# A change to a kernel

A Trainium2 kernel in raw Bass. Each change is traced through the code before it is run; then its result is given, and at the end why.

## The inputs

From the reference program:

~~~python
kernel_name = 'mk_xattn_ffn_d2_seqx_r4_84d180'
~~~

The reference program's inputs, by name, type and shape:

~~~text
x: float32 [2, 1024, 256]
ctx_1024: float32 [2, 154, 256]
mask_Bx1xSxS2_ik1: int32 [2, 1, 1024, 154]
L0_xattn_Wq: float32 [256, 256]
L0_xattn_Wk: float32 [256, 256]
L0_xattn_Wv: float32 [256, 256]
L0_ffn_w1: float32 [1024, 256]
L0_ffn_b1: float32 [1024]
L0_ffn_w2: float32 [256, 1024]
L0_ffn_b2: float32 [256]
L1_xattn_wq: float32 [256, 256]
L1_xattn_wk: float32 [256, 256]
L1_xattn_wv: float32 [256, 256]
L1_xattn_wo: float32 [256, 256]
L1_xattn_bq: float32 [256]
L1_xattn_bk: float32 [256]
L1_xattn_bv: float32 [256]
L1_xattn_bo: float32 [256]
L1_ffn_w1: float32 [1024, 256]
L1_ffn_b1: float32 [1024]
L1_ffn_w2: float32 [256, 1024]
L1_ffn_b2: float32 [256]
~~~

## The kernel

This version passes the check below. Parts that the changes do not touch are left out, as marked.

~~~python
from contextlib import ExitStack
import concourse.bass as bass
from concourse import mybir
ALU = mybir.AluOpType
ACT = mybir.ActivationFunctionType
AX_X = mybir.AxisListType.X
F32 = mybir.dt.float32
F32R = mybir.dt.float32r
BF16 = mybir.dt.bfloat16
F16 = mybir.dt.float16
F8 = mybir.dt.float8e4
I32 = mybir.dt.int32
U8 = mybir.dt.uint8
P = 128
B, S, D = 2, 1024, 256
NK = 154
KA = P
KR = NK - KA
H, HD = 16, 16
F = 1024
DC = D // P
FC = F // P
TB = 512
NBLK = B * S // TB
BPB = S // TB
TPB = TB // P
TPS = S // P
NT = B * S // P
HG = 4
QD = P // HG
NG = H // HG
GF = HG * HD
UNITS = 10
MD = 2
PACT = 5
LN_EPS = 1e-5
Q_EPS = 1e-8
RN = 1.5 * 2.0 ** 23
SHIFT = 17.0
CAP = 1.1128637547917594e36
def layers_kernel(nc, x, ctxT, maskT, ident, groupsel, wq0, wk0T, wv0T, w1_0, b1_0, w2_0, b2_0,
                  wq1T, wk1T, wv1T, wo1T, bq1, bk1, bv1, bo1, w1_1T, b1_1, w2_1T, b2_1, out):
    with ExitStack() as ctx:
        def sb(name, shape, dt=F32):
            return ctx.enter_context(nc.sbuf_tensor(name, shape, dt))
        def rounded_view(name, shape):
            with nc.sbuf_tensor(name, shape, F32R) as view:
                return view
        credits = {"pe": [], "act": [], "dve": [], "pool": [], "sp": []}
        credit_of = {}
        def sem(name):
            return ctx.enter_context(nc.semaphore(name))
        def ring(engine, name, n=1):
            s = sem(name)
            credits[engine].append((s, n))
            credit_of[name] = n
            return s
        def done(s, n):
            return n + credit_of.get(s.name, 0)
        def give_credits(eng, engine):
            for s, n in credits[engine]:
                eng.sem_inc(s, n)
        ps = ctx.enter_context(nc.psum_tensor("ps", [P, 8, 512], F32))
        x_sb = sb("x_sb", [P, NT, D])
# ... lines 65 to 79 left out
        mraw = big[:, 4096:8192].bitcast(I32).rearrange("p (k t) -> p k t", k=2)
        w2e = big[:, 8192:10240].rearrange("p (m d) -> p m d", m=FC)
        xn1 = big[:, 10240:14336].rearrange("p (t d) -> p t d", t=NT)
# ... lines 83 to 126 left out
        rstd = sb("rstd", [P, NT])
        nmr = sb("nmr", [P, NT])
# ... lines 129 to 153 left out
        mask = sb("mask", [P, 2, B * S], U8)
# ... lines 155 to 160 left out
        d_k0, d_q0, d_f0, d_mask, d_l1, d_f1, stored = (
            sem(n) for n in ("d_k0", "d_q0", "d_f0", "d_mask", "d_l1", "d_f1", "stored"))
# ... lines 163 to 168 left out
        k_zero, k_ctxr, k_mm, k_hi, k_lo, k_pad, v_mm, v_ev, m_ok, e_w2, e_b2, e_hi, e_lo, wq_hi, wq_lo = (
            sem(n) for n in ("k_zero", "k_ctxr", "k_mm", "k_hi", "k_lo", "k_pad", "v_mm", "v_ev", "m_ok", "e_w2", "e_b2",
                             "e_hi", "e_lo", "wq_hi", "wq_lo"))
        class Norm:
            def __init__(self, n, copier):
                self.stats, self.mv = ring("dve", f"ln{n}_stats"), ring("dve", f"ln{n}_mv")
                self.nmean = ring("pool", f"ln{n}_nmean")
                self.var, self.rstd, self.nmr, self.xn = (sem(f"ln{n}_{s}") for s in ("var", "rstd", "nmr", "xn"))
                self.T = ring("pe", f"ln{n}_T", TPB)
                self.xnT = ring(copier, f"ln{n}_xnT", 2)
                self.xnTl = ring("dve", f"ln{n}_xnTl", 2)
        LN = [Norm(n, "act") for n in range(4)]
# ... lines 181 to 191 left out
        t_qk, t_pv, t_OT, t_aT, t_op = (ring("pe", "t_" + n, c) for n, c in
                                        (("qk", UNITS), ("pv", NG), ("OT", TPB), ("aT", TPB), ("op", TPB)))
        t_exp, t_oT, t_aTe = ring("act", "t_exp", 2), ring("act", "t_oT", 2), sem("t_aTe")
        t_msk, t_rden = sem("t_msk"), sem("t_rden")
        t_attn, t_x3 = ring("dve", "t_attn", 1), ring("dve", "t_x3", 1)
# ... lines 197 to 199 left out
        def held(eng):
            eng.sem_inc(passed, 1)
        def last_unit(g):
            return UNITS // 2 * (g // 2) + 2 * (g % 2) + 2
        def prep_bank(blk, first):
            return first if isinstance(blk, int) and blk == 0 else 6
        def tiles(blk, j=0, n=1):
            return bass.ds(TPB * blk + j, n)
        def in_steps(eng, stages, early={}, chore=None):
            def step(s, r):
                for stage, lag in stages:
                    t = s - lag
                    if not isinstance(t, int) or 0 <= t < NT:
                        stage(t, (r - lag) % TPB)
            for s in range(2 * TPB):
                step(s, s % TPB)
                if s in early:
                    early[s]()
            with eng.Fori(2, NBLK) as i:
                for r in range(TPB):
                    step(TPB * i + r, r)
                    if chore:
                        chore(i - 2, r)
            for s in range(NT, NT + 7):
                step(s, s % TPB)
        def norm_tile_stats(dve, ln, src, t, j):
            dve.wait_ge(ln.mv, done(ln.mv, t - j))
            held(dve)
            nc.vector.bn_stats(st[:, j, :], src[:, bass.ds(t, 1), :]).then_inc(ln.stats, 1)
        def norm_block_stats(dve, ln, blk):
            dve.wait_ge(ln.nmean, done(ln.nmean, blk))
            dve.wait_ge(ln.stats, done(ln.stats, TPB * blk + TPB))
            held(dve)
            for j in range(TPB):
                nc.vector.bn_aggr(mv[:, j, :], st[:, j, :]).then_inc(ln.mv, 1)
            dve.wait_ge(ln.mv, done(ln.mv, TPB * blk + TPB))
            nc.vector.tensor_scalar(ve[:, tiles(blk, 0, TPB)], mv[:, :, 1], LN_EPS, None, ALU.add).then_inc(ln.var, 1)
        def norm_rstd(pool, ln, blk):
            sl = tiles(blk, 0, TPB)
            pool.wait_ge(ln.var, blk + 1)
            nc.gpsimd.tensor_tensor(rstd[:, sl], ve[:, sl], mhalf[:], ALU.pow).then_inc(ln.rstd, 1)
            nc.gpsimd.tensor_tensor(nmean[:, sl], mv[:, :, 0], minus[:], ALU.mult).then_inc(ln.nmean, 1)
            pool.wait_ge(ln.rstd, blk + 1)
            pool.wait_ge(ln.nmean, done(ln.nmean, blk + 1))
            nc.gpsimd.tensor_tensor(nmr[:, sl], nmean[:, sl], rstd[:, sl], ALU.mult).then_inc(ln.nmr, 1)
        def norm_apply(act, ln, src, t, j):
            act.wait_ge(ln.T, done(ln.T, t + 1 - TPB))
            nc.scalar.activation(stage[:, j, :], src[:, bass.ds(t, 1), :], ACT.Identity, bias=nmr[:, bass.ds(t, 1)],
                                 scale=rstd[:, bass.ds(t, 1)]).then_inc(ln.xn, 1)
        def norm_turn(pe, ln, t, j, first=0):
            pe.wait_ge(ln.xn, t + 1)
            pe.wait_ge(ln.xnT, done(ln.xnT, t - 1))
            if ln is LN[2] or ln is LN[3]:
                pe.wait_ge(ln.xnTl, done(ln.xnTl, t - 1))
            for c in range(DC):
                last = nc.tensor.transpose(ps[:, first + j % 2, c * P:(c + 1) * P], stage[:, j, c * P:(c + 1) * P], idf[:])
            last.then_inc(ln.T, 1)
        def turned(j, first=0):
            return ps[:, first + j % 2, 0:DC * P].rearrange("p (c t) -> p c t", c=DC)
        block = ctx.enter_context(nc.Block())
        @block.sync
        def _(sp):
            chunks = "(c p) n -> p c n"
            def row(v):
                return v.rearrange("(a d) -> a d", a=1).partition_broadcast(P)
            def load_x(blk):
                sp.dma_start(x_sb[:, TPB * blk:TPB * (blk + 1), :],
                             x[TB * blk:TB * (blk + 1), :].rearrange("(t p) d -> p t d", p=P)).then_inc(d_x[blk], 16)
# ... lines 268 to 279 left out
            sp.dma_start(b2row[:], row(b2_0)).then_inc(d_f0, 16)
            sp.dma_start(mraw[:, 0, :], maskT[0:KA, :]).then_inc(d_mask, 16)
            sp.wait_ge(raw_zero, 1)
            for j in range(HG):
                sp.dma_start(mraw[QD * j:QD * j + KR, 1, :], maskT[KA:NK, :]).then_inc(d_mask, 16)
            sp.dma_start(w2e, w2_1T.rearrange("(m p) d -> p m d", p=P)).then_inc(d_f1, 16)
            for w, s in ((wk1_sb, wk1T), (wv1_sb, wv1T), (wq1_sb, wq1T), (wo1_sb, wo1T)):
# ... lines 287 to 295 left out
            with sp.Fori(0, NBLK) as blk:
                sp.wait_ge(f_y, done(f_y, TPB * blk + TPB))
                sp.dma_start(out_v[:, tiles(blk, 0, TPB), :], x3[:, tiles(blk, 0, TPB), :]).then_inc(stored, 16)
            sp.wait_ge(stored, 16 * NBLK)
        @block.tensor
        def _(pe):
            mm = nc.tensor.matmul
            give_credits(pe, "pe")
            def bank(k, n, m=P):
                return ps[0:m, k, 0:n]
# ... lines 306 to 326 left out
            def turn0(t, j):
                norm_turn(pe, LN[0], t, j)
            def alpha(t, j):
                pe.wait_ge(LN[0].xnT, done(LN[0].xnT, t + 1))
                pe.wait_ge(a_prob, done(a_prob, t - 1))
                for k in range(DC):
                    last = mm(bank(2 + j % 2, NK), xnT[:, k, j * P:(j + 1) * P], g0[:, k, bass.ds(NK * (t // TPS), NK)],
                              start=(k == 0), stop=(k == DC - 1))
                last.then_inc(a_alpha, 1)
            def prob_turn(t, j):
                pe.wait_ge(a_prob, done(a_prob, t + 1))
                pe.wait_ge(a_probT, done(a_probT, t - 1))
                nc.tensor.transpose(ps[:, 4 + j % 2, 0:P], probs[:, j, 0:KA], idf[:])
                nc.tensor.transpose(ps[0:KR, 4 + j % 2, P:2 * P], probs[:, j, KA:NK], idf[:]).then_inc(a_PT, 1)
            def values0(t, j):
                pe.wait_ge(a_probT, done(a_probT, t + 1))
                pe.wait_ge(a_x1, done(a_x1, t - 1))
                b = bass.ds(t // TPS, 1)
                mm(bank(6 + j % 2, D), probT[:, j, 0, :], v0a[:, b, :], start=True, stop=False)
                mm(bank(6 + j % 2, D), probT[0:KR, j, 1, :], v0r[0:KR, b, :], start=False, stop=True).then_inc(a_AV, 1)
# ... lines 347 to 356 left out
            def values_projection(b):
                for k in range(DC):
                    mm(bank(6 + b, D), ctx_sb[:, k, b * NK:b * NK + KA], wv1_sb[:, k, :], start=(k == 0),
                       stop=(k == DC - 1))
                for k in range(DC):
                    last = mm(ps[:, 6 + b, D:2 * D], ctxr[:, b, k, :, :].rearrange("p h q -> p (h q)"), wv1_sb[:, k, :],
                              start=(k == 0), stop=(k == DC - 1))
                last.then_inc(v_mm, 1)
            def spread_max(n, at):
                pe.wait_ge(s_col, n)
                nc.tensor.transpose(ps[0:1, at, 0:P], sc[:, 0:1], idf[:]).then_inc(g_T, 1)
                pe.wait_ge(s_max, n)
                mm(ps[:, at, P:P + 1], ones_sb[0:1, :], sc[0:1, 1:2], start=True, stop=True).then_inc(g_bc, 1)
# ... lines 370 to 383 left out
            def input_turn(blk):
                pe.wait_ge(b_xq, blk + 1)
                pe.wait_ge(b_xqT, done(b_xqT, blk - 1))
                o = ps[:, 5 * (blk % 2), :].bitcast(BF16).rearrange("p (c t) -> p c t", c=DC)
                for c in range(DC):
                    for j in range(TPB):
                        last = nc.tensor.transpose(o[:, c, j * P:(j + 1) * P], xq[:, TPB * blk + j, c * P:(c + 1) * P],
                                                   idb[:])
                last.then_inc(b_T, 1)
            def first(pair, ms):
                for m in ms:
                    pe.wait_ge(b_h, done(b_h, FC * pair + m - 1))
                    if m == 0:
                        pe.wait_ge(b_xqT, done(b_xqT, 2 * pair + 2))
                    for h in range(2):
                        t = TB * (2 * pair + h)
                        for k in range(DC):
                            last = mm(bank(1 + 2 * (m % 2) + h, TB), w1qT[:, k, m * P:(m + 1) * P], xqT[:, k, t:t + TB],
                                      start=(k == 0), stop=(k == DC - 1))
                    last.then_inc(b_mm, 1)
# ... lines 404 to 413 left out
            first(1, range(4))
            pe.wait_ge(v_ev, B * (1 + HG))
            for h in range(2):
                o = ps[:, 6 + h, :].bitcast(BF16).rearrange("p (m d) -> p m d", d=D)
# ... lines 418 to 443 left out
            def queries(g, blk):
                pe.wait_ge(q_hi, done(q_hi, NG * blk + g - 1))
                pe.wait_ge(q_lo, done(q_lo, NG * blk + g - 1))
                if g == 0:
                    pe.wait_ge(LN[2].xnTl, done(LN[2].xnTl, TPB * blk + TPB))
                terms = [(w, r, k) for w, r in ((wqh, xnTh), (wqh, xnTl), (wql, xnTh)) for k in range(DC)]
                for n, (w, r, k) in enumerate(terms):
                    last = mm(bank(prep_bank(blk, 2) + g % 2, TB), w[:, k, g * P:(g + 1) * P], r[:, k, :],
                              start=(n == 0), stop=(n == len(terms) - 1))
                last.then_inc(q_mm, 1)
            def scores(u, b, blk):
                half, v = divmod(u, UNITS // 2)
                pe.wait_ge(t_exp, done(t_exp, UNITS * blk + u - 1))
# ... lines 457 to 462 left out
                for h in range(2):
                    if v == 0:
                        g = 2 * half + h
                        ks = [k[:, g, :, :].rearrange("p h q -> p (h q)") for k in (khr, klr)]
                    else:
                        g, head = 2 * half + (v - 1) // 2, 2 * ((v - 1) % 2) + h
                        ks = [k[:, g, head, :] for k in (kha, kla)]
                    for n, k in enumerate(ks):
                        last = mm(bank(2 * (u % 2) + h, TB), k, qs[:, g, :], start=(n == 0), stop=(n == 1))
                last.then_inc(t_qk, 1)
            def values(g, b, blk):
                half, gg = divmod(g, 2)
                u0 = UNITS // 2 * half
# ... lines 476 to 479 left out
                o = 4 + g % 2
                mm(bank(o, TB), vpack[:, b, g, :, :].rearrange("p h q -> p (h q)"), exps[:, u0, gg, :],
                   start=True, stop=False, skip_group_check=True)
                for j in range(HG):
                    last = mm(ps[QD * j:QD * (j + 1), o, :], vhead[:, b, HG * g + j, :],
                              exps[:, u0 + 1 + 2 * gg + j // 2, j % 2, :], start=False, stop=(j == HG - 1),
                              skip_group_check=True, tile_position=(0, QD * j))
                last.then_inc(t_pv, 1)
            def out_turn(j, blk):
                if j == 0:
                    pe.wait_ge(t_oT, done(t_oT, NG * blk + NG))
                    pe.wait_ge(q_lo, done(q_lo, NG * min(blk + 2, NBLK) - 1))
                pe.wait_ge(t_attn, done(t_attn, TPB * blk + j))
                for g in range(NG):
                    last = nc.tensor.transpose(ps[:, 6, g * P:(g + 1) * P], oT[:, g, j * P:(j + 1) * P], idf[:])
                last.then_inc(t_OT, 1)
            def attn_turn(j, blk):
                pe.wait_ge(t_attn, done(t_attn, TPB * blk + j + 1))
                pe.wait_ge(t_x3, done(t_x3, TPB * blk + j))
                if j == 0:
                    pe.wait_ge(q_lo, done(q_lo, NG * min(blk + 2, NBLK)))
                for c in range(DC):
                    last = nc.tensor.transpose(ps[:, 7, c * P:(c + 1) * P], attn[:, j, c * P:(c + 1) * P], idf[:])
                last.then_inc(t_aT, 1)
            def out_proj(j, blk):
                pe.wait_ge(t_aTe, TPB * blk + j + 1)
                for k in range(DC):
                    last = mm(ps[:, 7, D:2 * D], attnT[:, k, j * P:(j + 1) * P], wo1_sb[:, k, :],
                              start=(k == 0), stop=(k == DC - 1))
                last.then_inc(t_op, 1)
            def turn(j, blk):
                if blk == 0 and j == 0:
                    pe.wait_ge(b_h, done(b_h, FC * NBLK // 2))
                if j < 2 and blk > 1:
                    pe.wait_ge(t_attn, done(t_attn, TPB * (blk - 1)))
                    pe.wait_ge(t_x3, done(t_x3, TPB * (blk - 1)))
                norm_turn(pe, LN[2], TPB * blk + j, j, prep_bank(blk, 0))
            def attention(b, blk, first, last):
                for step, n in ((scores, 0), (out_turn, 0), (scores, 1), (out_turn, 1), (attn_turn, 0), (scores, 2),
                                (out_turn, 2), (scores, 3), (out_proj, 0), (attn_turn, 1), (out_turn, 3), (scores, 4),
                                (out_proj, 1), (attn_turn, 2), (scores, 5), (values, 0), (out_proj, 2),
                                (attn_turn, 3), (scores, 6), (out_proj, 3), (turn, 0), (scores, 7), (values, 1),
                                (turn, 1), (scores, 8), (turn, 2), (turn, 3), (scores, 9), (values, 2), (queries, 0),
                                (queries, 1), (values, 3), (queries, 2), (queries, 3)):
                    if step in (scores, values):
                        step(n, b, blk)
                    elif step in (turn, queries):
                        if not last:
                            step(n, blk + 1)
                    elif not first:
                        step(n, blk - 1)
            pe.wait_ge(wq_lo, 1)
            for j in range(TPB):
                turn(j, 0)
            for g in range(NG):
                queries(g, 0)
            second(NBLK - 1)
            for blk in range(NBLK):
                attention(blk // BPB, blk, blk == 0, blk == NBLK - 1)
            def turn3(j, blk):
                norm_turn(pe, LN[3], TPB * blk + j, j)
            def hidden(m, blk):
                pe.wait_ge(f_h8, done(f_h8, FC * blk + m + 1 - 4))
                if m == 0:
                    pe.wait_ge(LN[3].xnTl, done(LN[3].xnTl, TPB * blk + TPB))
                terms = [(w, r, k) for w, r in ((w1eh, 0), (w1eh, 1), (w1el, 0)) for k in range(DC)]
                for n, (w, r, k) in enumerate(terms):
                    last = mm(bank(2 + m % 4, TB), w[:, k, m * P:(m + 1) * P], xn3T[:, r, k, bass.ds(TB * blk, TB)],
                              start=(n == 0), stop=(n == len(terms) - 1))
                last.then_inc(f_mm, 1)
            def output(blk):
                pe.wait_ge(f_h8, done(f_h8, FC * blk + FC))
                for j in range(TPB):
                    pe.wait_ge(f_y16, done(f_y16, TPB * blk + j - 1))
                    held(pe)
                    for m in range(FC):
                        last = mm(bank(6 + j % 2, D), h8[:, blk % 2, m, j * P:(j + 1) * P], w2e8[:, m, :],
                                  start=(m == 0), stop=(m == FC - 1))
                    last.then_inc(f_out, 1)
# ... lines 559 to 561 left out
            for step, n in ((out_turn, 0), (turn3, 0), (turn3, 1), (out_turn, 1), (attn_turn, 0), (turn3, 2), (out_proj, 0),
# ... lines 563 to 568 left out
                else:
                    step(n, 0 if step is hidden else NBLK - 1)
            pe.wait_ge(t_x3, done(t_x3, NT))
            for blk in range(1, NBLK - 1):
                for step, n in ((hidden, 0), (hidden, 1), (hidden, 2), (hidden, 3), (turn3, 0), (turn3, 1), (hidden, 4),
# ... lines 574 to 581 left out
        def _(act):
# ... lines 583 to 590 left out
            def apply0(t, j):
                if j == 0:
                    act.wait_ge(LN[0].nmr, t // TPB + 1)
                norm_apply(act, LN[0], x_sb, t, j)
            def copy0(t, j):
                act.wait_ge(LN[0].T, done(LN[0].T, t + 1))
                act.wait_ge(a_alpha, done(a_alpha, t + 1 - TPB))
                nc.scalar.copy(xnT[:, :, j * P:(j + 1) * P], turned(j)).then_inc(LN[0].xnT, 1)
            def prob(t, j):
                act.wait_ge(a_nmax, t + 1)
                act.wait_ge(a_PT, done(a_PT, t + 1 - TPB))
                nc.scalar.activation(probs[:, j, :], ps[:, 2 + j % 2, 0:NK], ACT.Exp, bias=nmax[:, bass.ds(t, 1)],
                                     accum_out=rsum[:, bass.ds(t, 1)]).then_inc(a_prob, 1)
            def prob_copy(t, j):
                act.wait_ge(a_PT, done(a_PT, t + 1))
                act.wait_ge(a_AV, done(a_AV, t + 1 - TPB))
                nc.scalar.copy(probT[:, j, 0, :], ps[:, 4 + j % 2, 0:P])
                nc.scalar.copy(probT[0:KR, j, 1, :], ps[0:KR, 4 + j % 2, P:2 * P]).then_inc(a_probT, 1)
            def chore(b, r):
                if r == 0:
                    act.wait_ge(w_sc, 1)
                if r < 2:
                    for m in range(2 * r, 2 * r + 2):
                        f = bass.ds(FC // B * b + m, 1)
                        nc.scalar.activation(w1raw[:, f, :], w1raw[:, f, :], ACT.Copy, bias=RN, scale=rw1[:, f]
                                             ).then_inc(w_rn, 1)
                elif r == 2:
                    f = bass.ds(b, 1)
                    nc.scalar.activation(w2raw[:, f, :], w2raw[:, f, :], ACT.Copy, bias=RN, scale=rw2[:, f]
                                         ).then_inc(w_rn, 1)
# ... lines 621 to 624 left out
            for g in range(NG):
                act.wait_ge(k_mm, g + 1)
                nc.scalar.activation(kh[:, g, :].bitcast(F32R), ps[:, g, 0:B * NK], ACT.Identity,
                                     bias=bk1c[:, g:g + 1]).then_inc(k_hi, 1)
            act.wait_ge(LN[1].nmr, NBLK)
            for t in range(NT - TPB, NT):
                nc.scalar.activation(xn1[:, t, :], x_sb[:, t, :], ACT.Identity, bias=nmr[:, t:t + 1],
                                     scale=rstd[:, t:t + 1]).then_inc(LN[1].xn, 1)
            act.wait_ge(w_T, 1)
            nc.scalar.copy(r4[:, 0:1024].bitcast(BF16), ps[:, 4:6, :].bitcast(BF16).rearrange("p c f -> p (c f)")
                           ).then_inc(w_ev, 1)
            act.wait_ge(s_in_ok, 1)
            act.wait_ge(LN[1].xn, NT)
            for blk in range(0, NBLK, 2):
                xb = xn1[:, TPB * blk:TPB * (blk + 1), :]
# ... lines 640 to 652 left out
            with act.Fori(0, NBLK) as blk:
                for m in range(MD, FC):
                    h = hid[:, m, bass.ds(TB * blk, TB)]
                    nc.scalar.activation(h, h, ACT.Copy, bias=RN, scale=sc2[:, m:m + 1]).then_inc(c_rn, 1)
                act.wait_ge(c_mm, done(c_mm, TPB * (blk - 1)))
                for m in range(PACT, FC):
                    act.wait_ge(c_rn, (FC - MD) * blk + m - MD + 1)
                    nc.scalar.activation(hq[:, bass.ds(blk % 2, 1), m, :], hid[:, m, bass.ds(TB * blk, TB)], ACT.Relu,
                                         bias=rn_c[:]).then_inc(c_hqa, 1)
            def query_hi(g, blk):
                act.wait_ge(q_mm, done(q_mm, NG * blk + g + 1))
                act.wait_ge(t_qk, done(t_qk, UNITS * (blk - 1) + last_unit(g) + 1))
                nc.scalar.activation(qs[:, g, :], ps[:, prep_bank(blk, 2) + g % 2, :], ACT.Identity,
                                     bias=bq1c[:, g:g + 1]).then_inc(q_hi, 1)
            def apply(j, blk):
                if j == 0:
                    act.wait_ge(LN[2].nmr, blk + 1)
                norm_apply(act, LN[2], x_sb, TPB * blk + j, j)
            def xn_hi(j, blk):
                act.wait_ge(LN[2].T, done(LN[2].T, TPB * blk + j + 1))
                act.wait_ge(q_mm, done(q_mm, NG * blk))
                nc.scalar.copy(xnTh[:, :, j * P:(j + 1) * P], turned(j, prep_bank(blk, 0))).then_inc(LN[2].xnT, 1)
            def exp(u, blk):
                act.wait_ge(t_qk, done(t_qk, UNITS * blk + u + 1))
                act.wait_ge(t_pv, done(t_pv, NG * (blk - 1) + 2 * (u // (UNITS // 2)) + 2))
                nc.scalar.activation(exps[:, u], ps[:, 2 * (u % 2):2 * (u % 2) + 2, :], ACT.Exp, scale=HD ** -0.5,
                                     bias=shift_c[:]).then_inc(t_exp, 1)
            def group_copy(g, blk):
                act.wait_ge(t_pv, done(t_pv, NG * blk + g + 1))
                act.wait_ge(t_OT, done(t_OT, TPB * blk))
                nc.scalar.copy(oT[:, g, :], ps[:, 4 + g % 2, :]).then_inc(t_oT, 1)
            def out_copy(j, blk):
                act.wait_ge(t_aT, done(t_aT, TPB * blk + j + 1))
                act.wait_ge(t_op, done(t_op, TPB * (blk - 1) + j + 1))
                nc.scalar.copy(attnT[:, :, j * P:(j + 1) * P],
                               ps[:, 7, 0:D].rearrange("p (c t) -> p c t", c=DC)).then_inc(t_aTe, 1)
            def attention(blk, first, last):
                for step, n in ((exp, 0), (exp, 1), (out_copy, 0), (exp, 2), (exp, 3), (out_copy, 1), (apply, 0),
                                (exp, 4), (out_copy, 2), (apply, 1), (exp, 5), (group_copy, 0), (apply, 2),
                                (out_copy, 3), (exp, 6), (apply, 3), (xn_hi, 0), (exp, 7), (group_copy, 1),
                                (xn_hi, 1), (exp, 8), (xn_hi, 2), (xn_hi, 3), (exp, 9), (group_copy, 2),
                                (query_hi, 0), (query_hi, 1), (group_copy, 3), (query_hi, 2), (query_hi, 3)):
                    if step in (exp, group_copy):
                        step(n, blk)
                    elif step in (apply, xn_hi, query_hi):
                        if not last:
                            step(n, blk + 1)
                    elif not first:
                        step(n, blk - 1)
            act.wait_ge(LN[0].T, done(LN[0].T, NT))
            for j in range(TPB):
                apply(j, 0)
            for j in range(TPB):
                xn_hi(j, 0)
            for g in range(NG):
                query_hi(g, 0)
            attention(0, True, False)
            with act.Fori(1, NBLK - 1) as blk:
                attention(blk, False, False)
            attention(NBLK - 1, False, True)
            def apply3(blk):
                act.wait_ge(LN[3].nmr, blk + 1)
                for j in range(TPB):
                    norm_apply(act, LN[3], x3, TPB * blk + j, j)
            def xn3_hi(j, blk):
                act.wait_ge(LN[3].T, done(LN[3].T, TPB * blk + j + 1))
                nc.scalar.copy(xn3T[:, 0, :, bass.ds(P * (TPB * blk + j), P)], turned(j)).then_inc(LN[3].xnT, 1)
            def relu(m, blk):
                act.wait_ge(f_mm, done(f_mm, FC * blk + m + 1))
                act.wait_ge(f_out, done(f_out, TPB * (blk - 1)))
                held(act)
                nc.scalar.activation(h8[:, blk % 2, m, :], ps[:, 2 + m % 4, :], ACT.Relu,
                                     bias=b1e[:, m:m + 1], saturate=False).then_inc(f_h8, 1)
            act.wait_ge(LN[2].T, done(LN[2].T, NT))
            act.wait_ge(t_pv, done(t_pv, NG * NBLK))
            apply3(0)
            for step, n in ((xn3_hi, 0), (xn3_hi, 1), (out_copy, 0), (xn3_hi, 2), (xn3_hi, 3), (out_copy, 1), (relu, 0),
                            (out_copy, 2), (relu, 1), (out_copy, 3), (relu, 2)):
                step(n, NBLK - 1 if step is out_copy else 0)
            apply3(1)
            for step, n in ((relu, 3), (xn3_hi, 0), (xn3_hi, 1), (relu, 4), (xn3_hi, 2), (xn3_hi, 3), (relu, 5), (relu, 6),
                            (relu, 7)):
                step(n, 1 if step is xn3_hi else 0)
            for blk in range(1, NBLK - 1):
                apply3(blk + 1)
                for step, n in ((relu, 0), (relu, 1), (relu, 2), (relu, 3), (xn3_hi, 0), (xn3_hi, 1), (relu, 4),
                                (xn3_hi, 2), (xn3_hi, 3), (relu, 5), (relu, 6), (relu, 7)):
                    step(n, blk + 1 if step is xn3_hi else blk)
            for m in range(FC):
                relu(m, NBLK - 1)
        @block.gpsimd
        def _(pool):
            give_credits(pool, "pool")
            nc.gpsimd.memset(mhalf[:], -0.5).then_inc(pool_const, 1)
            nc.gpsimd.memset(minus[:], -1.0).then_inc(pool_const, 1)
            nc.gpsimd.memset(shift_c[:], -SHIFT).then_inc(pool_const, 1)
            nc.gpsimd.memset(rn_c[:], -RN).then_inc(pool_const, 1)
            nc.gpsimd.memset(mraw[:, 1, :], 0).then_inc(raw_zero, 1)
            pool.wait_ge(pool_const, 2)
            norm_rstd(pool, LN[0], 0)
            norm_rstd(pool, LN[0], 1)
            nc.gpsimd.memset(ctxr[:], 0.0).then_inc(k_zero, 1)
            nc.gpsimd.memset(vhead[:], 0.0).then_inc(k_zero, 1)
            nc.gpsimd.memset(vpack[:], 0.0).then_inc(k_zero, 1)
            pool.wait_ge(k_zero, 3)
            zeros = ctxr[:].rearrange("p b c h q -> p (b c h q)")
            for k in (khr, klr):
                nc.gpsimd.tensor_copy(k[:].rearrange("p g h q -> p (g h q)"), zeros).then_inc(k_zero, 1)
            nc.gpsimd.memset(vhead[:, :, :, HD:HD + 1], 1.0).then_inc(k_zero, 1)
            for j in range(HG):
                pool.wait_ge(k_zero, 6 + j)
                nc.gpsimd.memset(vpack[QD * j:QD * (j + 1), :, :, j, HD:HD + 1], 1.0).then_inc(k_zero, 1)
            pool.wait_ge(k_zero, 6 + HG)
            pool.wait_ge(d_k0, 32)
            for b in range(B):
                nc.gpsimd.tensor_copy(
                    ctxr[:, b, :, :, 0:KR],
                    ctx_sb[:, :, b * NK + KA:(b + 1) * NK].unsqueeze(2).broadcast_to((P, DC, HG, KR))).then_inc(k_ctxr, 1)
            for blk in range(2, NBLK):
                norm_rstd(pool, LN[0], blk)
            for b in range(B):
                norm_rstd(pool, LN[1], b)
                f, c = slice(FC // B * b, FC // B * (b + 1)), slice(b, b + 1)
                pool.wait_ge(w_rn, (FC // B + 1) * (b + 1))
                nc.gpsimd.tensor_scalar(w1q[:, f, :], w1raw[:, f, :], 1.0, -RN, ALU.mult, ALU.add).then_inc(w_q, 1)
                nc.gpsimd.tensor_scalar(w2q[:, c, :], w2raw[:, c, :], 1.0, -RN, ALU.mult, ALU.add).then_inc(w_q, 1)
            for blk in range(B, NBLK):
                norm_rstd(pool, LN[1], blk)
            def heads_keys(g, b):
                for parts, src in (((kha, khr), kh), ((kla, klr), kl)):
                    for k, at, n in ((parts[0], b * NK, KA), (parts[1], b * NK + KA, KR)):
                        nc.gpsimd.tensor_tensor(
                            k[:, g, :, 0:n], src[:, g, at:at + n].unsqueeze(1).broadcast_to((P, HG, n)),
                            gsel[:].unsqueeze(2).broadcast_to((P, HG, n)), ALU.mult).then_inc(k_pad, 1)
            pool.wait_ge(d_q0, 64)
            for g in range(NG):
                pool.wait_ge(k_lo, g + 1)
                heads_keys(g, 0)
            pool.wait_ge(k_mm, NG)
            nc.gpsimd.tensor_copy(wqh[:], wq1_sb[:]).then_inc(wq_hi, 1)
            pool.wait_ge(wq_hi, 1)
            nc.gpsimd.tensor_tensor(wql[:], wq1_sb[:], wqh[:].bitcast(F32), ALU.subtract).then_inc(wq_lo, 1)
            pool.wait_ge(LN[1].xn, NT)
            with pool.Fori(0, NBLK) as blk:
                pool.wait_ge(c_mul, done(c_mul, TPB * blk + TPB))
                nc.gpsimd.tensor_tensor(x_sb[:, tiles(blk, 0, TPB), :], x_sb[:, tiles(blk, 0, TPB), :], ymul[:],
                                        ALU.add).then_inc(c_x2, 1)
                norm_rstd(pool, LN[2], blk)
            def bias(blk):
                pool.wait_ge(LN[2].xn, TPB * blk + TPB)
                nc.gpsimd.tensor_tensor(x_sb[:, tiles(blk, 0, TPB), :], x_sb[:, tiles(blk, 0, TPB), :],
                                        bo1row[:].unsqueeze(1).broadcast_to((P, TPB, D)), ALU.add).then_inc(q_xb, 1)
            bias(0)
            bias(1)
            for g in range(NG):
                pool.wait_ge(t_qk, done(t_qk, UNITS * (BPB - 1) + last_unit(g) + 1))
                heads_keys(g, 1)
            norm_rstd(pool, LN[3], 0)
            bias(2)
            norm_rstd(pool, LN[3], 1)
            pool.wait_ge(c_x2, done(c_x2, NBLK))
            nc.gpsimd.tensor_copy(w1eh[:], w1e_sb[:]).then_inc(e_hi, 1)
            pool.wait_ge(e_hi, 1)
            nc.gpsimd.tensor_tensor(w1el[:], w1e_sb[:], w1eh[:].bitcast(F32), ALU.subtract).then_inc(e_lo, 1)
            bias(3)
            norm_rstd(pool, LN[3], 2)
            norm_rstd(pool, LN[3], 3)
        @block.vector
        def _(dve):
            chain = [0]
            def link(ins):
                chain[0] += 1
                ins.then_inc(s_chain, 1)
                dve.wait_ge(s_chain, chain[0])
            give_credits(dve, "dve")
            nc.vector.memset(ones_sb[:], 1.0).then_inc(dve_const, 1)
            def norm_stats0(blk):
                dve.wait_ge(d_x[blk], 16)
                for j in range(TPB):
                    norm_tile_stats(dve, LN[0], x_sb, TPB * blk + j, j)
                norm_block_stats(dve, LN[0], blk)
            norm_stats0(0)
# ... lines 835 to 837 left out
            def neg_max(t, j):
                dve.wait_ge(a_alpha, done(a_alpha, t + 1))
                nc.vector.tensor_reduce(nmax[:, bass.ds(t, 1)], ps[:, 2 + j % 2, 0:NK], AX_X, ALU.max,
                                        negate=True).then_inc(a_nmax, 1)
            def add(t, j):
                tile = bass.ds(t, 1)
                dve.wait_ge(a_prob, done(a_prob, t + 1))
                nc.vector.reciprocal(rinv[:, tile], rsum[:, tile]).then_inc(a_rinv, 1)
                dve.wait_ge(a_rinv, t + 1)
                dve.wait_ge(a_AV, done(a_AV, t + 1))
                nc.vector.scalar_tensor_tensor(out=x_sb[:, tile, :], in0=ps[:, 6 + j % 2, 0:D], scalar=rinv[:, tile],
                                               in1=x_sb[:, tile, :], op0=ALU.mult, op1=ALU.add).then_inc(a_x1, 1)
            def stats1(t, j):
                dve.wait_ge(a_x1, done(a_x1, t + 1))
                nc.vector.tensor_reduce(rowmax[:, bass.ds(t, 1)], x_sb[:, bass.ds(t, 1), :], AX_X,
                                        ALU.max).then_inc(a_rmax, 1)
                norm_tile_stats(dve, LN[1], x_sb, t, j)
                if j == TPB - 1:
                    norm_block_stats(dve, LN[1], t // TPB)
            def apply1(blk, js):
                if 0 in js:
                    dve.wait_ge(LN[1].nmr, blk + 1)
                for j in js:
                    nc.vector.tensor_scalar(xn1[:, tiles(blk, j), :], x_sb[:, tiles(blk, j), :], rstd[:, tiles(blk, j)],
                                            nmr[:, tiles(blk, j)], ALU.mult, ALU.add).then_inc(LN[1].xn, 1)
            def weights(n):
                if n == 0:
                    dve.wait_ge(d_f0, 64)
                if n < 4:
                    w, sw = ((w1raw, sw1), (w2raw, sw2))[n // 2]
                    f = slice(n % 2 * sw.shape[1] // 2, (n % 2 + 1) * sw.shape[1] // 2)
                    nc.vector.tensor_reduce(sw[:, f], w[:, f, :], AX_X, ALU.max, apply_absolute_value=True
                                            ).then_inc(w_abs, 1)
                elif n == 4:
                    dve.wait_ge(w_abs, 4)
                    for sw in (sw1, sw2):
                        nc.vector.tensor_scalar(sw[:], sw[:], Q_EPS, 1.0 / 127.0, ALU.max, ALU.mult).then_inc(w_s, 1)
                else:
                    dve.wait_ge(w_s, 2)
                    nc.vector.reciprocal(rw1[:], sw1[:])
                    nc.vector.reciprocal(rw2[:], sw2[:]).then_inc(w_sc, 1)
            def early5():
                weights(2)
                dve.wait_ge(LN[0].nmr, NBLK)
            def early7():
                weights(4)
                weights(5)
            def chore(b, r):
                if r < 2:
                    if r == 0:
                        dve.wait_ge(d_mask, 16 * (1 + HG))
                    nc.vector.tensor_scalar(mask[:, r, bass.ds(S * b, S)], mraw[:, r, bass.ds(S * b, S)], 0, None,
                                            ALU.not_equal).then_inc(m_ok, 1)
                else:
                    apply1(b, range(2 * (r - 2), 2 * (r - 1)))
            in_steps(dve, ((neg_max, 2), (add, 5), (stats1, 6)),
                     {1: lambda: norm_stats0(2), 2: lambda: weights(0), 3: lambda: norm_stats0(3), 4: lambda: weights(1),
                      5: early5, 6: lambda: weights(3), 7: early7}, chore)
            def spread_max(n, at, s):
                dve.wait_ge(g_T, n)
                nc.vector.tensor_reduce(sc[0:1, 1:2], ps[0:1, at, 0:P], AX_X, ALU.max).then_inc(s_max, 1)
                dve.wait_ge(g_bc, n)
                link(nc.vector.tensor_scalar(sc[:, s:s + 1], ps[:, at, P:P + 1], Q_EPS, 1.0 / 255.0, ALU.max, ALU.mult))
                link(nc.vector.reciprocal(sc[:, s + 1:s + 2], sc[:, s:s + 1]))
            for g in range(NG):
                dve.wait_ge(k_hi, g + 1)
                nc.vector.scalar_tensor_tensor(out=kl[:, g, :].bitcast(F32R), in0=ps[:, g, 0:B * NK],
                                               scalar=bk1c[:, g:g + 1], in1=kh[:, g, :], op0=ALU.add,
                                               op1=ALU.subtract).then_inc(k_lo, 1)
            apply1(2, range(TPB))
            dve.wait_ge(LN[1].nmr, NBLK)
            dve.wait_ge(a_rmax, NT)
            link(nc.vector.tensor_tensor(xmax[:], rowmax[:], rstd[:], ALU.mult))
            link(nc.vector.tensor_tensor(xmax[:], xmax[:], nmr[:], ALU.add))
            nc.vector.tensor_reduce(sc[:, 0:1], xmax[:], AX_X, ALU.max).then_inc(s_col, 1)
            dve.wait_ge(w_sc, 1)
            for c in range(DC):
                nc.vector.tensor_scalar(diag2[:, c, :], idf[:], sw2[:, c:c + 1], None, ALU.mult).then_inc(w_diag, 1)
            spread_max(1, 3, 2)
            nc.vector.tensor_copy(sc[:, 6:7], sc[:, 2:3]).then_inc(s_in_ok, 1)
            def quantised_input(blk):
                dve.wait_ge(b_rnd if blk % 2 else b_rn, blk // 2 + 1)
                xb = slice(TPB * blk, TPB * (blk + 1))
                nc.vector.tensor_scalar(xq[:, xb, :], xn1[:, xb, :], -RN, 0.0, ALU.add, ALU.max).then_inc(b_xq, 1)
            dve.wait_ge(LN[1].xn, NT)
            dve.wait_ge(w_q, 2 * B)
            for blk in range(1, NBLK, 2):
                xb = xn1[:, TPB * blk:TPB * (blk + 1), :]
                nc.vector.tensor_scalar(xb, xb, sc[:, 3:4], RN, ALU.mult, ALU.add).then_inc(b_rnd, 1)
            dve.wait_ge(w_row, 1)
            nc.vector.tensor_copy(sw2row[:], ps[:, 2, 0:D]).then_inc(w_rowe, 1)
            quantised_input(0)
            quantised_input(1)
            link(nc.vector.tensor_scalar(s1w[:], sw1[:], sc[:, 2:3], None, ALU.mult))
            link(nc.vector.reciprocal(r1w[:], s1w[:]))
            link(nc.vector.tensor_tensor(b1i[:], b1c[:], r1w[:], ALU.mult))
            link(nc.vector.tensor_scalar(b1i[:], b1i[:], RN, None, ALU.add))
            link(nc.vector.tensor_scalar(b1i[:], b1i[:], -RN, None, ALU.add))
            quantised_input(2)
            quantised_input(3)
            dve.wait_ge(m_ok, 2 * B)
            dve.wait_ge(e_w2, 1)
            dve.wait_ge(b_xqT, done(b_xqT, 2))
            def hidden_max(pair, m):
                dve.wait_ge(b_mm, FC * pair + m + 1)
                nc.vector.tensor_scalar(
                    hid[:, m, 2 * TB * pair:2 * TB * (pair + 1)],
                    ps[:, 1 + 2 * (m % 2):3 + 2 * (m % 2), :].rearrange("p h t -> p (h t)"), b1i[:, m:m + 1],
                    -1.0e38, ALU.add, ALU.max, accum_out=hmx[:, m, pair:pair + 1]).then_inc(b_h, 1)
            def values_cache():
                dve.wait_ge(k_zero, 6 + HG)
                for b in range(B):
                    dve.wait_ge(v_mm, b + 1)
                    nc.vector.tensor_tensor(
                        vhead[:, b, :, 0:HD], ps[:, 6 + b, 0:D].rearrange("p (h d) -> p h d", d=HD),
                        bv1row[:].rearrange("p (h d) -> p h d", d=HD), ALU.add).then_inc(v_ev, 1)
                    for j in range(HG):
                        q = slice(QD * j, QD * (j + 1))
                        nc.vector.tensor_tensor(
                            vpack[q, b, :, j, 0:HD],
                            ps[q, 6 + b, D:2 * D].rearrange("p (g h d) -> p g h d", h=HG, d=HD)[:, :, j, :],
                            bv1row[q].rearrange("p (g h d) -> p g h d", h=HG, d=HD)[:, :, j, :], ALU.add).then_inc(v_ev, 1)
            for pair in range(NBLK // 2):
                for m in range(FC):
# ... lines 962 to 965 left out
            link(nc.vector.tensor_reduce(hm8[:], hmx[:], AX_X, ALU.max))
            link(nc.vector.tensor_tensor(hm8[:], hm8[:], s1w[:], ALU.mult))
            nc.vector.tensor_reduce(sc[:, 0:1], hm8[:], AX_X, ALU.max).then_inc(s_col, 1)
            spread_max(2, 5, 4)
            nc.vector.tensor_scalar(sc2[:], s1w[:], sc[:, 5:6], None, ALU.mult).then_inc(s_hid_ok, 1)
            dve.wait_ge(w_T, 2)
            dve.wait_ge(s_hid_ok, 1)
            dve.wait_ge(LN[1].nmr, NBLK)
            def quantised(blk):
                for m in range(MD):
                    h = hid[:, m, bass.ds(TB * blk, TB)]
                    nc.vector.tensor_scalar(h, h, sc2[:, m:m + 1], RN, ALU.mult, ALU.add).then_inc(c_rnd, 1)
                dve.wait_ge(c_mm, done(c_mm, TPB * (blk - 1)))
                for m in range(PACT):
                    if m < MD:
                        dve.wait_ge(c_rnd, MD * blk + m + 1)
                    else:
                        dve.wait_ge(c_rn, (FC - MD) * blk + m - MD + 1)
                    nc.vector.tensor_scalar(hq[:, bass.ds(blk % 2, 1), m, :], hid[:, m, bass.ds(TB * blk, TB)], -RN, 0.0,
                                            ALU.add, ALU.max).then_inc(c_hqd, 1)
            def scaled(blk):
                dve.wait_ge(c_x2, done(c_x2, blk))
                for j in range(TPB):
                    dve.wait_ge(c_mm, done(c_mm, TPB * blk + j + 1))
                    nc.vector.tensor_tensor(ymul[:, j, :], ps[:, 4 + j, 0:D], sw2row[:], ALU.mult).then_inc(c_mul, 1)
            def stats2(blk):
                dve.wait_ge(c_x2, done(c_x2, blk + 1))
                for j in range(TPB):
                    norm_tile_stats(dve, LN[2], x_sb, TPB * blk + j, j)
                norm_block_stats(dve, LN[2], blk)
# ... lines 996 to 999 left out
            link(nc.vector.tensor_scalar(bqrow[:], bqrow[:], RN, None, ALU.add))
            nc.vector.tensor_scalar(bqrow[:], bqrow[:], -RN, None, ALU.add).then_inc(s_row_ok, 1)
            quantised(1)
            scaled(0)
# ... lines 1004 to 1007 left out
            def xn_lo(j, blk):
                t = TPB * blk + j
                dve.wait_ge(LN[2].xnT, done(LN[2].xnT, t + 1))
                nc.vector.tensor_tensor(xnTl[:, :, j * P:(j + 1) * P], turned(j, prep_bank(blk, 0)),
                                        xnTh[:, :, j * P:(j + 1) * P].bitcast(F32), ALU.subtract).then_inc(LN[2].xnTl, 1)
            def query_lo(g, blk):
                dve.wait_ge(q_hi, done(q_hi, NG * blk + g + 1))
                nc.vector.scalar_tensor_tensor(out=qs[GF:P, g, :], in0=ps[GF:P, prep_bank(blk, 2) + g % 2, :],
                                               scalar=bq1c[GF:P, g:g + 1], in1=qs[GF:P, g, :].bitcast(F32), op0=ALU.add,
                                               op1=ALU.subtract).then_inc(q_lo, 1)
            def masked(u, blk):
                k = 1 if u % (UNITS // 2) == 0 else 0
                dve.wait_ge(t_exp, done(t_exp, UNITS * blk + u + 1))
                nc.vector.scalar_tensor_tensor(
                    out=exps[:, u], in0=exps[:, u], scalar=CAP,
                    in1=mask[:, k, bass.ds(TB * blk, TB)].unsqueeze(1).broadcast_to((P, 2, TB)),
                    op0=ALU.min, op1=ALU.mult).then_inc(t_msk, 1)
            def norm_den(j, blk):
                o = ps[:, 6, :].rearrange("p (h q) -> p h q", q=QD)
                dve.wait_ge(t_OT, done(t_OT, TPB * blk + j + 1))
                nc.vector.reciprocal(rden[:, j, :], o[:, :, HD]).then_inc(t_rden, 1)
                dve.wait_ge(t_rden, TPB * blk + j + 1)
                dve.wait_ge(t_aT, done(t_aT, TPB * (blk - 1) + j + 1))
                nc.vector.tensor_tensor(attn[:, j, :].rearrange("p (h d) -> p h d", d=HD), o[:, :, 0:HD],
                                        rden[:, j, :].unsqueeze(2).broadcast_to((P, H, HD)), ALU.mult).then_inc(t_attn, 1)
            def residual(j, blk):
                if j == 0:
                    dve.wait_ge(q_xb, blk + 1)
                dve.wait_ge(t_op, done(t_op, TPB * blk + j + 1))
                nc.vector.tensor_tensor(x3[:, tiles(blk, j), :], x_sb[:, tiles(blk, j), :],
                                        ps[:, 7, D:2 * D].unsqueeze(1), ALU.add).then_inc(t_x3, 1)
            def stats(j, blk):
                dve.wait_ge(t_x3, done(t_x3, TPB * blk + j + 1))
                norm_tile_stats(dve, LN[3], x3, TPB * blk + j, j)
                if j == TPB - 1:
                    norm_block_stats(dve, LN[3], blk)
            def attention(blk, first, last):
                for step, n in ((norm_den, 0), (masked, 0), (norm_den, 1), (masked, 1), (norm_den, 2), (masked, 2),
                                (residual, 0), (norm_den, 3), (masked, 3), (residual, 1), (masked, 4), (residual, 2),
                                (masked, 5), (residual, 3), (masked, 6), (xn_lo, 0), (stats, 0), (masked, 7),
                                (xn_lo, 1), (stats, 1), (masked, 8), (xn_lo, 2), (xn_lo, 3), (masked, 9),
                                (query_lo, 0), (stats, 2), (query_lo, 1), (query_lo, 2), (query_lo, 3), (stats, 3)):
                    if step is masked:
                        step(n, blk)
                        if first and n == 4:
                            stats2(NBLK - 1)
                    elif step in (xn_lo, query_lo):
                        if not last:
                            step(n, blk + 1)
                    elif not first:
                        step(n, blk - 1)
            for j in range(TPB):
                xn_lo(j, 0)
            for g in range(NG):
                query_lo(g, 0)
            stats2(NBLK - 2)
            scaled(NBLK - 1)
            attention(0, True, False)
            dve.wait_ge(LN[2].nmr, NBLK)
            with dve.Fori(1, NBLK - 1) as blk:
                attention(blk, False, False)
            attention(NBLK - 1, False, True)
            def xn3_lo(j, blk):
                t = TPB * blk + j
                dve.wait_ge(LN[3].xnT, done(LN[3].xnT, t + 1))
                nc.vector.tensor_tensor(xn3T[:, 1, :, bass.ds(P * t, P)], turned(j),
                                        xn3T[:, 0, :, bass.ds(P * t, P)].bitcast(F32), ALU.subtract
                                        ).then_inc(LN[3].xnTl, 1)
            def result(blk):
                for j in range(TPB):
                    t = TPB * blk + j
                    dve.wait_ge(f_out, done(f_out, t + 1))
                    dve.wait_ge(f_y, done(f_y, t + 1 - TPB))
                    nc.vector.tensor_tensor(y16[:, j, :], ps[:, 6 + j % 2, 0:D], b2e16, ALU.add).then_inc(f_y16, 1)
                for j in range(TPB):
                    dve.wait_ge(f_y16, done(f_y16, TPB * blk + j + 1))
                    nc.vector.tensor_tensor(x3[:, tiles(blk, j), :], x3[:, tiles(blk, j), :],
                                            y16[:, j, :].unsqueeze(1), ALU.add).then_inc(f_y, 1)
            for step, j in ((norm_den, 0), (xn3_lo, 0), (xn3_lo, 1), (norm_den, 1), (xn3_lo, 2), (residual, 0),
                            (norm_den, 2), (xn3_lo, 3), (residual, 1), (norm_den, 3), (residual, 2), (residual, 3)):
# ... lines 1088 to 1102 left out
def kernel(x, ctx_1024, mask_Bx1xSxS2_ik1, L0_xattn_Wq, L0_xattn_Wk, L0_xattn_Wv, L0_ffn_w1, L0_ffn_b1, L0_ffn_w2,
# ... lines 1104 to 1108 left out
    def t(a):
        return np.asarray(a).T
    def cols(a):
        return np.asarray(a).reshape(-1, P).T
    def twice(a):
        g = a.reshape(-1, NG, 1, GF)
        return np.concatenate([g, g], axis=2).reshape(a.shape[:-1] + (NG * P,))
    inputs = {
# ... lines 1117 to 1120 left out
        "groupsel": np.tile(np.kron(np.eye(HG, dtype=np.float32), np.ones((HD, 1), np.float32)), (2, 1)),
# ... lines 1122 to 1131 left out
    aps = [nc.dram_tensor(n, a.shape, mybir.dt.from_np(a.dtype), kind="ExternalInput").ap() for n, a in inputs.items()]
    out = nc.dram_tensor("out", (B * S, D), F32, kind="ExternalOutput").ap()
# ... lines 1134 to 1137 left out
~~~

## The check

Each version is built for the chip and then run in the instruction-level simulator with its race detector on. The run must end, and the outputs must be finite and agree with the reference within bounds. A version can fail by a data race, a semaphore race, a deadlock, NaN or inf, wrong values, a read of memory that it has not written, or a refusal by the build. The simulator fills memory that was never written with NaN and refuses most reads of bytes that still belong to an earlier tile.

## Change 1, to the kernel above

~~~diff
--- before.py
+++ after.py
@@ -495,14 +495,15 @@
                 last.then_inc(t_OT, 1)
             def attn_turn(j, blk):
                 pe.wait_ge(t_attn, done(t_attn, TPB * blk + j + 1))
-                pe.wait_ge(t_x3, done(t_x3, TPB * blk + j))
                 if j == 0:
+                    pe.wait_ge(t_x3, done(t_x3, TPB * blk))
                     pe.wait_ge(q_lo, done(q_lo, NG * min(blk + 2, NBLK)))
                 for c in range(DC):
                     last = nc.tensor.transpose(ps[:, 7, c * P:(c + 1) * P], attn[:, j, c * P:(c + 1) * P], idf[:])
                 last.then_inc(t_aT, 1)
             def out_proj(j, blk):
                 pe.wait_ge(t_aTe, TPB * blk + j + 1)
+                pe.wait_ge(t_x3, done(t_x3, TPB * blk + j))
                 for k in range(DC):
                     last = mm(ps[:, 7, D:2 * D], attnT[:, k, j * P:(j + 1) * P], wo1_sb[:, k, :],
                               start=(k == 0), stop=(k == DC - 1))
@@ -516,9 +517,9 @@
                 norm_turn(pe, LN[2], TPB * blk + j, j, prep_bank(blk, 0))
             def attention(b, blk, first, last):
                 for step, n in ((scores, 0), (out_turn, 0), (scores, 1), (out_turn, 1), (attn_turn, 0), (scores, 2),
-                                (out_turn, 2), (scores, 3), (out_proj, 0), (attn_turn, 1), (out_turn, 3), (scores, 4),
-                                (out_proj, 1), (attn_turn, 2), (scores, 5), (values, 0), (out_proj, 2),
-                                (attn_turn, 3), (scores, 6), (out_proj, 3), (turn, 0), (scores, 7), (values, 1),
+                                (out_turn, 2), (attn_turn, 1), (scores, 3), (out_proj, 0), (out_turn, 3),
+                                (attn_turn, 2), (scores, 4), (out_proj, 1), (attn_turn, 3), (scores, 5), (values, 0),
+                                (out_proj, 2), (scores, 6), (out_proj, 3), (turn, 0), (scores, 7), (values, 1),
                                 (turn, 1), (scores, 8), (turn, 2), (turn, 3), (scores, 9), (values, 2), (queries, 0),
                                 (queries, 1), (values, 3), (queries, 2), (queries, 3)):
                     if step in (scores, values):
@@ -687,11 +688,11 @@
                 nc.scalar.copy(attnT[:, :, j * P:(j + 1) * P],
                                ps[:, 7, 0:D].rearrange("p (c t) -> p c t", c=DC)).then_inc(t_aTe, 1)
             def attention(blk, first, last):
-                for step, n in ((exp, 0), (exp, 1), (out_copy, 0), (exp, 2), (exp, 3), (out_copy, 1), (apply, 0),
-                                (exp, 4), (out_copy, 2), (apply, 1), (exp, 5), (group_copy, 0), (apply, 2),
-                                (out_copy, 3), (exp, 6), (apply, 3), (xn_hi, 0), (exp, 7), (group_copy, 1),
-                                (xn_hi, 1), (exp, 8), (xn_hi, 2), (xn_hi, 3), (exp, 9), (group_copy, 2),
-                                (query_hi, 0), (query_hi, 1), (group_copy, 3), (query_hi, 2), (query_hi, 3)):
+                for step, n in ((exp, 0), (exp, 1), (out_copy, 0), (exp, 2), (out_copy, 1), (exp, 3), (out_copy, 2),
+                                (exp, 4), (out_copy, 3), (apply, 0), (exp, 5), (group_copy, 0), (apply, 1),
+                                (apply, 2), (exp, 6), (apply, 3), (xn_hi, 0), (exp, 7), (group_copy, 1), (xn_hi, 1),
+                                (exp, 8), (xn_hi, 2), (xn_hi, 3), (exp, 9), (group_copy, 2), (query_hi, 0),
+                                (query_hi, 1), (group_copy, 3), (query_hi, 2), (query_hi, 3)):
                     if step in (exp, group_copy):
                         step(n, blk)
                     elif step in (apply, xn_hi, query_hi):
@@ -1043,7 +1044,7 @@
                     norm_block_stats(dve, LN[3], blk)
             def attention(blk, first, last):
                 for step, n in ((norm_den, 0), (masked, 0), (norm_den, 1), (masked, 1), (norm_den, 2), (masked, 2),
-                                (residual, 0), (norm_den, 3), (masked, 3), (residual, 1), (masked, 4), (residual, 2),
+                                (norm_den, 3), (residual, 0), (masked, 3), (residual, 1), (masked, 4), (residual, 2),
                                 (masked, 5), (residual, 3), (masked, 6), (xn_lo, 0), (stats, 0), (masked, 7),
                                 (xn_lo, 1), (stats, 1), (masked, 8), (xn_lo, 2), (xn_lo, 3), (masked, 9),
                                 (query_lo, 0), (stats, 2), (query_lo, 1), (query_lo, 2), (query_lo, 3), (stats, 3)):
~~~

### Trace

1. The diff, hunk by hunk.
- PE `attn_turn`: the `t_x3` wait now runs only for `j == 0`, with count `TPB * blk`. Bank 7, columns 0:256.
- PE `out_proj`: gains `pe.wait_ge(t_x3, done(t_x3, TPB * blk + j))`. Bank 7, columns 256:512.
- PE `attention`: `(attn_turn, 1)` moves before `(scores, 3)` and `(out_proj, 0)`; `(attn_turn, 2)` and `(attn_turn, 3)` each move ahead of the preceding `out_proj`. Semaphores `t_aT`, `t_op`, `t_OT`, `t_qk`.
- ACT `attention`: `out_copy` 1 to 3 move earlier; `apply` 0 and 1 move later. Bank 7 columns 0:256 into `attnT`.
- DVE `attention`: `(norm_den, 3)` now precedes `(residual, 0)`. Banks 6 and 7.

2. Who uses bank 7. `attn_turn(j)` writes `ps[:, 7, c * P:(c + 1) * P]` for c = 0, 1, so columns 0:256 for every j, with no alternation. `out_copy(j)` on ACT reads `ps[:, 7, 0:D]`, the same columns. `out_proj(j)` writes `ps[:, 7, D:2 * D]` and `residual(j)` on DVE reads it. There is one buffer per half, and all four accesses share one 2 KiB bank and all four quadrants.

3. Order before the change. `attn_turn(j)` waited for `residual(j-1)`; that followed `out_proj(j-1)` through `t_op`, and that followed `out_copy(j-1)` through `t_aTe`. The removed wait therefore carried two orders: bank 7 columns 256:512 being read, and columns 0:256 having been copied out by ACT.

4. The new wait in `out_proj`. `t_x3` has credit 1, so `done(t_x3, 4*blk + j)` asks for 4*blk + j real increments. For attention body blk = 1 the tail steps run with blk 0: `out_proj(0)` asks for 0, `out_proj(1)` for 1 (`residual(0)`), `out_proj(3)` for 3. Reuse of columns 256:512 by `out_proj` is thus closed against `residual(j-1)`. The question is what now protects columns 0:256.

5. Could the reorder deadlock? Take body blk = 1. `norm_den(3)` waits `t_OT` for four turns. PE issues `out_turn(3)` after `out_proj(0)`, which needs `out_copy(0)` and zero residuals. ACT reaches `out_copy(0)` after `exp` 0 and 1, which need `scores` 0 and 1 only. So `out_turn(3)` runs, `norm_den(3)` runs, then `residual(0)` has its `t_op` of 1. `attn_turn(2)` needs `norm_den(2)`, which follows `masked(1)` on DVE. `masked(2)` needs `exp(2)`, which follows `out_copy(0)` on ACT. `scores(4)` waits `t_exp` for u - 1 = 3 plus credit 2, so at least 3 real `exp` steps, 0 to 2.

6. That count is corrected: `done` adds credit 2 and `give_credits` also adds 2, so the real requirement is UNITS * blk + u - 1 increments. For u = 4 that is `exp` 0, 1, 2 of this block, as stated; for u = 2 it is `exp(0)`, and for u = 3 `exp(1)`. `out_copy(2)` waits for `attn_turn(2)`, which precedes `scores(4)` on PE, so ACT does not block on a later item. `attn_turn(3)` needs `norm_den(3)`, reachable by step 5, and `out_proj(1)` needs `residual(0)`, placed just after it. `out_copy(3)` needs `attn_turn(3)`, issued before `scores(5)`, and `exp(4)` precedes it on ACT. No cycle appears in the printed lines.

7. Is `out_copy(0)` finished before `attn_turn(1)` writes? PE order: `scores(0)`, `out_turn(0)`, `scores(1)`, `out_turn(1)`, `attn_turn(0)`, `scores(2)`, `out_turn(2)`, `attn_turn(1)`. Waits on that path in body blk = 1:
- `scores(2)`: at least 10 + 1 exps, so `exp(0)` of this block.
- `out_turn(2)`: `done(t_attn, 2)`, so `norm_den` 0 and 1; its `t_oT` waits belong to j = 0.
- `attn_turn(1)`: `done(t_attn, 2)`, `norm_den(1)` again; the `t_x3` and `q_lo` waits are skipped because j is 1.
None names `t_aTe`.

8. Is the order implied through another engine? `norm_den(1)` waits `t_OT` for 2 and `t_aT` for `TPB * (blk - 1) + 2`, a PE count of an earlier block. DVE before it holds `norm_den(0)` and `masked(0)`, which needs `exp(0)`. ACT order is `exp(0)`, `exp(1)`, `out_copy(0)`, so proof of `exp(0)` says nothing about `out_copy(0)`; `exp(2)` or a later step on ACT, or `t_aTe` itself, would. `exp(2)` is first required by `scores(4)` or `masked(2)`, both after this point or off its path. The first PE wait on `out_copy(0)` is `pe.wait_ge(t_aTe, TPB * blk + j + 1)` in `out_proj(0)`, now issued after `attn_turn(1)`. Lines 457 to 462 of `scores` are left out, and could hold a wait; none is assumed.

9. Consequence. ACT `out_copy(0)` may read columns 0:256 while PE writes transpose 1 over them, or after it, in which case `attnT` slot 0 takes the rows of tile 1. ACT reading and PE writing one bank and quadrant is also exactly what the Trainium skill's PSUM page says raises `PSUM_COLLISION`, with no arbitration. `out_copy` waits for `t_aT` to reach its turn, which is a lower bound, so a later `attn_turn` does not stop it.

10. The same question for later tiles. `attn_turn(2)` comes after `scores(3)` (needs `exp(1)`), `out_proj(0)` (needs `out_copy(0)`) and `out_turn(3)` (needs `norm_den(2)`, which follows `masked(1)`). `out_copy(1)` sits after `exp(2)` on ACT, so nothing orders it either. `attn_turn(3)` follows `scores(4)` (`exp(2)`) and waits for `norm_den(3)`, which follows `masked(2)`; that again proves only `exp(2)`, while `out_copy(2)` comes after `exp(3)`.

11. The two halves of the bank. After `attn_turn(1)`, ACT may run `out_copy(1)`, reading columns 0:256, while PE runs `out_proj(0)`, writing 256:512. `out_proj(0)` needs `t_aTe` of 1 for `out_copy(0)`, not for 1. `attn_turn(3)` likewise has no wait on `residual(1)` or `residual(0)`, so a PE write may meet a DVE read of columns 256:512. Disjoint columns do not help: the PSUM page gives the collision per bank and quadrant.

12. Remaining places. ACT moves of `apply`: it writes `stage[:, j]` under its own `ln.T` wait, still before `xn_hi`. `norm_den(3)` before `residual(0)`: banks 6 and 7 differ, and `attn[:, 3]` is guarded by `t_aT`. `attnT[:, :, j*P...]` in `out_copy(j)` is guarded by `t_op` of the previous block. The final PE tail is only partly printed; it starts `(attn_turn, 0)`, `(out_proj, 0)` and its rest is not guessed.

13. Weighing. No space or operand legality changes, and no cycle was found. The unordered pair `attn_turn(1)` write against `out_copy(0)` read exists in the first body that runs the tail steps, blk = 1, and repeats for j = 2 and 3, accompanied by cross-half conflicts in bank 7. Wrong values would be a timing-dependent result of the same fault, met after the race itself. The forecast is a data race on PSUM bank 7.

Verdict before the run: it fails with a data race (chance of passing: 4 in 100).

### Result

The version failed with a data race.

~~~text
PsumBankConflict: PSUM bank conflict (core 0): PE WRITE(ps) and the earlier Activation READ(ps) both use PSUM bank 7, partitions 0-31, and nothing orders them: the earlier instruction is Activation instruction #188 and engine PE is only synchronized with Activation instructions through #186.
Prior Instruction I-2839 : ACT TensorCopy wait:S[t_op]>=R[Activation_tmp_2836] out=[dt.float32@big_set+15360:[[16384, 128], [512, 2], [1, 128]]] in=[dt.float32@ps_set+3584:[[4096, 128], [1, 256]]]  update:S[t_aTe]++1
Current Instruction I-1207 :  PE Matmult wait:S[t_attn]>=3 out=[dt.float32@ps_set+3584:[[4096, 128], [1, 128]]] in=[dt.float32@idf_set:[[128, 128], [1, 128]], dt.float32@big_set+12544:[[16384, 128], [1, 128]]] start_tensor_calc=True stop_tensor_calc=True is_transpose=True tile_size=(128, 128) tile_position=(0, 0) 
~~~

## Trying a fix

Steps 7 and 8 found it: `S[t_attn]>=3` is credit 1 plus 2, hence `attn_turn(1, 0)`; Activation #188 is `out_copy(0, 0)`, and PE knows Activation only through #186. Steps 10 and 11 name the remaining bank 7 pairs, which need `t_aTe` and `t_x3` waits too.

~~~diff
--- before.py
+++ after.py
@@ -496,12 +496,14 @@
             def attn_turn(j, blk):
                 pe.wait_ge(t_attn, done(t_attn, TPB * blk + j + 1))
+                pe.wait_ge(t_x3, done(t_x3, TPB * blk + max(j - int(blk < NBLK - 1), 0)))
                 if j == 0:
-                    pe.wait_ge(t_x3, done(t_x3, TPB * blk))
                     pe.wait_ge(q_lo, done(q_lo, NG * min(blk + 2, NBLK)))
+                else:
+                    pe.wait_ge(t_aTe, TPB * blk + j)
                 for c in range(DC):
                     last = nc.tensor.transpose(ps[:, 7, c * P:(c + 1) * P], attn[:, j, c * P:(c + 1) * P], idf[:])
                 last.then_inc(t_aT, 1)
             def out_proj(j, blk):
-                pe.wait_ge(t_aTe, TPB * blk + j + 1)
+                pe.wait_ge(t_aTe, TPB * blk + min(j + 1 + int(blk < NBLK - 1), TPB))
                 pe.wait_ge(t_x3, done(t_x3, TPB * blk + j))
                 for k in range(DC):
~~~

Each turn now follows the previous copy and the last projection's residual; each projection in the loop also follows the copy of the turn issued ahead of it. The final block keeps one turn per projection, so `blk < NBLK - 1` restores its original waits and avoids waiting for a later turn. The printed orders show no cycle: `residual(0)` needs only `out_turn(3)` and `out_proj(0)`, both before `attn_turn(2)`. Left-out waits in `scores` and `values` remain the risk. Chance of passing: 89 in 100.

The patched version passed the check.

The run confirms that the added waits order the bank 7 accesses it executed (not run on a chip), and that no left-out wait deadlocks. The patch cures the fault and keeps the early turns; a projection no longer overlaps the next tile's copy. "restores its original waits" is inexact: redundant `t_aTe` and `t_x3` waits stay. "needs only" is false: `residual(0)` also follows `masked(2)` on DVE and waits for `q_xb`. That steps 10 and 11 "name the remaining bank 7 pairs" is false too: they leave out, for one, `attn_turn(2)` against `residual(0)`, which the patch orders as well. "keeps one turn per projection" rests on left-out lines, because only the start of the final block's order on PE is printed.

## Why change 1 failed

By the Trainium skill's PSUM page, two engines may not overlap in one bank and quadrant, even at disjoint columns. Before the change, the `t_x3` wait in `attn_turn` covered both halves, through `residual`, `out_proj` and `out_copy` of the previous tile.

A chip could be harmed too (not run): overlap there raises `PSUM_COLLISION`, with wrong data and no stall, and a late copy would put tile 1 into `attnT` slot 0.

The trace in hindsight. The forecast was right, by the right cause. Steps 7 and 8 decided it: no printed wait reaches `out_copy(0)` before `attn_turn(1)`.

Step 5 is false in "need `scores` 0 and 1 only": `exp` also waits for `t_pv`, here for two `values` of the block before, which PE issued earlier, so no cycle follows. Step 11 goes too far in naming `residual(0)`: `attn_turn(3)` has no such wait of its own, but `out_proj(1)` is issued before it on PE and waits `t_x3` for one real increment of that block, so `residual(0)` is covered; only `residual(1)` is open. Step 12 is false in "it starts `(attn_turn, 0)`, `(out_proj, 0)`": the printed tail starts `(out_turn, 0)`, `(turn3, 0)`. It also passes over that tail's loss of the same `t_x3` wait: by the printed waits `attn_turn(j)` for `j` above 0 could there meet `residual(j-1)` reading the other half, unless a step in the left-out part of the tail orders them.

The result settles step 8's doubt about the lines of `scores` left out: they hold no wait that orders this pair. The run stopped before the further conflicts of steps 10 and 11 were reported; the waits of the patched version order those pairs.

To carry over. When a step that accesses a PSUM bank is moved ahead of another step on its engine, or loses a wait, list which accesses by other engines the old order and wait covered through a chain, including those to other columns of the same bank and quadrant. Then find the wait or chain of waits that still orders each one, at every place that calls the step.
